# A change to a kernel

A Trainium2 kernel in raw Bass. Each change is traced through the code before it is run; then its result is given, and at the end why.

## The inputs

The reference program's inputs, by name, type and shape:

~~~text
L0_attn_a_x: float32 [8, 1024, 128]
L0_attn_a_Wqkv: float32 [384, 128]
L0_attn_a_bqkv: float32 [384]
L0_attn_a_gq: float32 [128]
L0_attn_a_gk: float32 [128]
L0_attn_a_Wout: float32 [128, 128]
L0_attn_a_bout: float32 [128]
L0_attn_a_gout: float32 [128]
L0_attn_b_time_decay: float32 [128]
L0_attn_b_time_first: float32 [128]
L0_attn_b_time_mix_k: float32 [1, 1, 128]
L0_attn_b_time_mix_v: float32 [1, 1, 128]
L0_attn_b_time_mix_r: float32 [1, 1, 128]
L0_attn_b_Wk: float32 [128, 128]
L0_attn_b_Wv: float32 [128, 128]
L0_attn_b_Wr: float32 [128, 128]
L0_attn_b_Wo: float32 [128, 128]
L0_ffn_Wr: float32 [8, 128]
L0_ffn_br: float32 [8]
L0_ffn_Wl1: float32 [8, 128, 512]
L0_ffn_bl1: float32 [8, 512]
L0_ffn_Wl2: float32 [8, 256, 128]
L0_ffn_bl2: float32 [8, 128]
L0_ffn_biases_N: float32 [8]
~~~

## The kernel

This version passes the check below. Parts that the changes do not touch are left out, as marked.

~~~python
from contextlib import ExitStack
import concourse.bass as bass
from concourse import mybir
F32 = mybir.dt.float32
F32R = mybir.dt.float32r
BF16 = mybir.dt.bfloat16
I32 = mybir.dt.int32
U32 = mybir.dt.uint32
ALU = mybir.AluOpType
ACT = mybir.ActivationFunctionType
AX = mybir.AxisListType
P = 128
BATCH, SEQ, D = 8, 1024, 128
TOKENS = BATCH * SEQ
TPC = 4
CHUNK = TPC * P
HALVES = SEQ // CHUNK
# ... lines 18 to 20 left out
NE, TOPK, HID = 8, 2, 256
HCH = HID // P
ROW_W = D + 2
NO_RESULT = TOKENS * TOPK
# ... lines 25 to 33 stand in the diff
LN_EPS, RMS_EPS, LIN_EPS = 1e-5, 1.1920929e-07, 1e-6
NO_PAST = -1e38
B_QKV, B_OUT = 0, 3 * D
B_ALL = B_OUT + D
K_ID, K_TRI, K_BLOCK = 0, P, 2 * P
# ... lines 39 to 46 left out
def program(nc, x, cosine, sine, consts, w_qkv, w_out, g_qk, g_qk_swapped, g_out, bias_cols, w_router,
            router_rows, w_up, w_down, up_bias, down_bias, channel, w_k, w_v, w_r, w_o, out):
    with ExitStack() as ctx:
        def sb(name, shape, dt=F32):
            return ctx.enter_context(nc.sbuf_tensor(name, shape, dt))
        def sem(name):
            return ctx.enter_context(nc.semaphore(name))
        def sem2(name):
            return [sem(f"{name}{c}") for c in range(HALVES)]
        def dram(name, shape, dt=F32):
            return nc.dram_tensor(name, shape, dt).ap()
# ... lines 58 to 64 stand in the diff
        wout_sb = sb("wout_sb", [P, D])
        wrouter_sb = sb("wrouter_sb", [P, NE])
# ... lines 67 to 73 stand in the diff
        gout_sb = sb("gout_sb", [P, D])
        rope_c = sb("rope_c", [P, SEQ // P, 2 * D])
        rope_s = sb("rope_s", [P, SEQ // P, 2 * D])
# ... lines 77 to 94 left out
        ident = k_sb[:, K_ID:K_ID + P]
# ... lines 96 to 112 left out
        rstd2 = halves("rstd2_", [P, TPC])
        hffn_t = halves("hffn_t", [P, CHUNK])
# ... lines 115 to 121 stand in the diff
        kf, onorm = ([a[:, 1 + c * CHUNK:1 + (c + 1) * CHUNK].rearrange("p (j d) -> p j d", d=D) for c in range(HALVES)]
                     for a in (num, den))
# ... lines 124 to 160 left out
        ntile_i = sb("ntile_i", [P, NE], I32)
# ... lines 162 to 166 left out
        tail_i = sb("tail_i", [P, NE], I32)
        last_row = sb("last_row", [P, 1])
        expert_all = sb("expert_all", [P, LOADED])
# ... lines 170 to 178 stand in the diff
        final_out = xsum + xmid
        hseq = sb("hseq", [P, 1 + SEQ])
        top = sb("top", [P, 1 + SEQ])
# ... lines 182 to 185 left out
        rwkv = squares[:].rearrange("p a j n -> p (a j n)")
        hmix_t = halves("hmix_t", [P, CHUNK])
# ... lines 188 to 200 stand in the diff
                      for a in (hseq, top, num, den) for i in range(HALVES)])
        final_y = back_x + [expo[:, i, :].rearrange("p (m d) -> p m d", d=D) for i in range(2)]
        banks = ctx.enter_context(nc.psum_tensor("banks", [P, 8, CHUNK], F32))
        bank = [banks[:, i, :] for i in range(8)]
        tiles4 = lambda a: a.rearrange("p (j n) -> p j n", j=TPC)
        ps_half = [bank[0], bank[1]]
        ps_small = bank[2]
        ps_vk = bank[3]
        ps_turn = [bank[4], bank[5]]
        ps_qkv = [bank[6], bank[7]]
        ps_den = [ps_turn[c][:, 0:TPC * HEADS].rearrange("p (j h) -> p j h", j=TPC) for c in range(HALVES)]
        ps_score = ps_small[:, 0:BT * NE].rearrange("p (j e) -> p j e", e=NE)
        ps_rank = ps_small[:, 64:64 + BT * NE].rearrange("p (j e) -> p j e", e=NE)
        ps_count = ps_small[:, 128:128 + NE]
        ps_up = [banks[:, 2 * i:2 * i + 2, :].rearrange("p a (h n) -> p (a h) n", n=XROWS) for i in range(2)]
        ps_xt, ps_y = ([a[:, 0:XROWS] for a in bank[i:i + 2]] for i in (4, 6))
        pair = lambda i: banks[:, i:i + 2, :].rearrange("p a n -> p (a n)")
        ps_r = pair(0)
        ps_turn3 = bank[3]
        ps_k, ps_v = pair(4), pair(6)
        consts_in, weights_in, rope_in, experts_in = sem("consts_in"), sem("weights_in"), sem("rope_in"), sem("experts_in")
        bias_in, split_out, rows_in, rows_zero = sem("bias_in"), sem("split_out"), sem("rows_in"), sem("rows_zero")
        dve_step, act_step, place_step = sem("dve_step"), sem("act_step"), sem("place_step")
        setup_done, split_done = sem("setup_done"), sem("split_done")
# ... lines 225 to 227 left out
        qkv_done, qkv_taken, qkdev_ready, qkrstd_ready, rotated_ready = (
            sem("qkv_done"), sem("qkv_taken"), sem2("qkdev_ready"), sem2("qkrstd_ready"), sem2("rotated_ready"))
        kf_ready, qf_ready, qf_turned, qft_ready = sem2("kf_ready"), sem2("qf_ready"), sem2("qf_turned"), sem2("qft_ready")
        vk_ready, state_ready, res_ready = sem("vk_ready"), sem("state_ready"), sem("res_ready")
# ... lines 232 to 236 left out
        score_ready, member_ready, rank_ready = sem("score_ready"), sem("member_ready"), sem("rank_ready")
        place_ready = sem("place_ready")
        queued = sem2("queued")
# ... lines 240 to 252 stand in the diff
        k_ready, v_ready, r_ready = sem("k_ready"), sem("v_ready"), sem("r_ready")
        past_expo, past_ex, now_expo, gap_ready, now_ex, er_ready = (
            sem("past_expo"), sem("past_ex"), sem("now_expo"), sem("gap_ready"), sem("now_ex"), sem("er_ready"))
        ev_ready = sem("ev_ready")
        xold_copied = sem2("xold_copied")
        rwkv_ready, mixed_ready = sem2("rwkv_ready"), sem2("mixed_ready")
        final_in, out_stored = ([sem(f"{name}{i}") for i in range(RING)] for name in ("final_in", "out_stored"))
        final_x_in = sem("final_x_in")
        final_weighted, final_first, final_ready = sem("final_weighted"), sem("final_first"), sem("final_ready")
        block = ctx.enter_context(nc.Block())
# ... lines 263 to 287 stand in the diff
            for c in range(HALVES):
                sp.dma_start(xin[c][:], rows(x, c)).then_inc(x_loaded[c], 16)
            for group, loaded in ((FIRST_USED, consts_in), (ROPE, rope_in), (WEIGHTS, weights_in)):
                for dst, src in group:
                    sp.dma_start(dst, src).then_inc(loaded, 16)
            for c in range(HALVES):
                sp.dma_start(xold[c][:], rows(x, c)).then_inc(xold_loaded[c], 16)
            for dst, src in EXPERTS:
                sp.dma_start(dst, src).then_inc(experts_in, 16)
            def load_results(chunk, dst, loaded):
                rows_of = result_dram[bass.ds(chunk * (CHUNK * TOPK), CHUNK * TOPK), :]
                sp.dma_start(dst.rearrange("p (j k) d -> p j k d", k=TOPK),
                             rows_of.rearrange("(j p k) d -> p j k d", p=P, k=TOPK)).then_inc(loaded, 16)
            def store(c, m, dst, row):
                sp.wait_ge(xres_ready[c], m)
                sp.dma_start(rows(dst, row * HALVES + c), xres[c][:]).then_inc(x_stored[c], 16)
            def tails(f):
                sp.wait_ge(tail_ready, f + 1)
                for e in range(NE):
                    row = sp.value_load(tail_i[0:1, e:e + 1], min_val=0, max_val=NE * REGION - XROWS)
                    sp.dma_start(queue_dram[bass.ds(row, XROWS), :].rearrange("(h p) w -> p h w", p=P),
                                 tail_rows[:, None, :].to_broadcast([P, XPARTS, ROW_W])).then_inc(tails_queued, 16)
            def experts(f):
                tails(f)
                for c in range(HALVES):
                    sp.wait_ge(queued[c], 16 + SCATTERS * BATCH * (f + 1))
                sp.wait_ge(tails_queued, 16 * NE * (f + 1))
                sp.wait_ge(table_ready, f + 1)
# ... lines 316 to 330 stand in the diff
            def next_residual(m):
                for c in range(HALVES):
                    store(c, m, x1_dram, m - 1)
                    sp.dma_start(xold[c][:], rows(x, m * HALVES + c)).then_inc(xold_loaded[c], 16)
            for c in range(HALVES):
                sp.wait_ge(h_ready[c], 1)
                sp.dma_start(xin[c][:], rows(x, HALVES + c)).then_inc(x_loaded[c], 16)
            with sp.Fori(1, BATCH - 1) as m:
                for c in range(HALVES):
                    sp.wait_ge(h_ready[c], m + 1)
                    sp.dma_start(xin[c][:], rows(x, m * HALVES + (HALVES + c))).then_inc(x_loaded[c], 16)
                next_residual(m)
            next_residual(BATCH - 1)
            for c in range(HALVES):
                store(c, BATCH, x1_dram, BATCH - 1)
                sp.wait_ge(x_stored[c], 16 * (BATCH + 1))
                sp.dma_start(xin[c][:], rows(x1_dram, c)).then_inc(x_loaded[c], 16)
            experts(FIRST)
            def load_sums(m):
                for c in range(HALVES):
                    sp.wait_ge(xsum_ready[c], m)
                    sp.dma_start(xin[c][:], rows(x1_dram, m * HALVES + c)).then_inc(x_loaded[c], 16)
                    load_results(m * HALVES + c, back_x[c], results_in[c])
            load_sums(1)
            with sp.Fori(BATCH + 1, 2 * BATCH - 1) as m:
# ... lines 356 to 358 left out
            for c in range(HALVES):
                store(c, 2 * BATCH - 1, x3_dram, BATCH - 2)
# ... lines 361 to 367 stand in the diff
            def load_final(i, chunk):
                load_results(chunk, final_y[i], final_in[i])
            def store_final(i, chunk):
                sp.dma_start(rows(out, chunk), final_out[i][:]).then_inc(out_stored[i], 16)
            for i in range(RING):
                load_final(i, i)
            with sp.Fori(1, CHUNKS // RING) as n:
                for i in range(RING):
                    sp.wait_ge(final_ready, n * RING + (i + 1 - RING))
                    load_final(i, n * RING + i)
                    store_final(i, n * RING + (i - RING))
            for i in range(RING):
                sp.wait_ge(final_ready, CHUNKS - RING + i + 1)
                store_final(i, CHUNKS - RING + i)
            for i in range(RING):
                sp.wait_ge(out_stored[i], 16 * (CHUNKS // RING + 1))
        @block.gpsimd
        def _(pool):
            def scatter(m):
                pool.wait_ge(place_ready, m)
                pool.sem_inc(place_taken, 1)
                for c in range(HALVES):
                    for j in range(TPC):
                        for k in range(TOPK):
                            at = (c * TPC + j) * TOPK + k
                            nc.gpsimd.indirect_dma_start(
# ... lines 394 to 407 stand in the diff
            pool.wait_ge(split_out, 3 * 16)
            pool.wait_ge(rows_zero, 1)
            pool.dma_start(bias_rows[0:3, :], split_dram).then_inc(rows_in, 16)
# ... lines 411 to 420 stand in the diff
            def combine(c, m):
                pool.wait_ge(x_loaded[c], m * 16 + 16 * BATCH)
                pool.wait_ge(weighted[c], m)
                y = back_x[c].rearrange("p (j k) d -> p j k d", k=TOPK)
                nc.gpsimd.tensor_tensor(xsum[c][:], xin[c][:], y[:, :, 0, :], ALU.add).then_inc(first_added[c], 1)
                pool.wait_ge(first_added[c], m)
                nc.gpsimd.tensor_tensor(xsum[c][:], xsum[c][:], y[:, :, 1, :], ALU.add).then_inc(xsum_ready[c], 1)
            def next_sums(m):
                for c in range(HALVES):
                    pool.wait_ge(xold_copied[c], m)
                    pool.wait_ge(h_ready[c], m + BATCH)
                    pool.sem_inc(place_taken, 1)
# ... lines 433 to 443 left out
        def _(act):
# ... lines 445 to 452 left out
            def deviations(c, m, var, moment, dev, ready):
                act.wait_ge(var[c], m)
                nc.scalar.activation(dev[c][:], moment[c][:, :, 1], ACT.Sqrt, bias=ln_eps[:, 0:1]).then_inc(ready[c], 1)
# ... lines 456 to 491 left out
            def attention(done, turned, ahead):
# ... lines 493 to 519 left out
                if done is not None:
                    for c in both:
                        copy_turned(c, done, h2_turned, ps_half[c], hffn_t[c][:], h2t_ready)
                if ahead is not None:
                    for c in both:
                        norms(c, ahead)
            def plan(f):
                if f == FIRST:
                    act.wait_ge(weights_in, 16 * len(WEIGHTS))
                    nc.scalar.activation(exp_decay[:], ch_sb[:, V_DECAY:V_DECAY + 1], ACT.Exp)
                act.wait_ge(gate_in, f + 1)
# ... lines 531 to 562 stand in the diff
                last.then_inc(done, 1)
            def weight(m):
                nc.scalar.activation(gate[:].rearrange("p (j k) -> p j k", k=TOPK),
                                     gate_all[:, bass.ds(m * BT - BT, BT), :], ACT.Copy).then_inc(gate_taken, 1)
                act.wait_ge(gate_taken, m)
                for c in range(HALVES):
                    act.wait_ge(results_in[c], m * 16)
                    weigh(back_x[c], gate[:, c * TPC * TOPK:(c + 1) * TPC * TOPK], weighted[c])
                act.wait_ge(weighted[HALVES - 1], m)
            def weight_final(n):
                nc.scalar.activation(gate4[:].rearrange("p (j k) -> p j k", k=TOPK),
                                     gate_all[:, bass.ds(n * (RING * TPC) - RING * TPC, RING * TPC), :], ACT.Copy).then_inc(gate_taken, 1)
# ... lines 575 to 579 left out
            def way_in(m):
# ... lines 581 to 584 left out
                for c in range(HALVES):
                    act.wait_ge(h_turned[c], m)
                    nc.scalar.activation(hseq[:, 1 + c * CHUNK:1 + (c + 1) * CHUNK], ps_turn3, ACT.Copy).then_inc(ht_ready[c], 1)
            def keep_sums(m, before):
                for c in range(HALVES):
                    act.wait_ge(xsum_ready[c], m)
                    if before is not None:
                        act.wait_ge(mixed_ready[c], before)
                    nc.scalar.activation(xmid[c][:], xsum[c][:], ACT.Copy).then_inc(xold_copied[c], 1)
            def exponentials(m):
                act.wait_ge(past_expo, m)
                nc.scalar.activation(expo[:, 2:4, :], expo[:, 2:4, :], ACT.Exp).then_inc(past_ex, 1)
                act.wait_ge(now_expo, m)
                nc.scalar.activation(expo[:, 0, :], gap, ACT.Relu)
                nc.scalar.activation(expo[:, 1, :], gap, ACT.Relu, scale=-1.0).then_inc(gap_ready, 1)
# ... lines 600 to 648 left out
        def _(pe):
# ... lines 650 to 653 left out
            def bias(dst, column, width, stop):
# ... lines 655 to 706 left out
            def attention(done, turned, ahead):
# ... lines 708 to 712 left out
                if done is not None:
                    for c in both:
                        pe.wait_ge(attn_ready[c], done)
# ... lines 716 to 723 left out
                if ahead is not None:
                    for c in both:
                        pe.wait_ge(h_ready[c], ahead)
# ... lines 727 to 730 left out
                if done is not None:
                    for c in both:
                        turn_for_router(c, done)
                    scores(done)
                if turned is not None:
                    read_state(turned)
                if done is not None:
                    ranks(done)
            def plan(f):
# ... lines 740 to 784 stand in the diff
                    if c:
                        pe.wait_ge(ht_ready[0], m)
                    turn(ps_turn3, hmix[c]).then_inc(h_turned[c], 1)
            def project(dst, i, halves=range(HALVES)):
                for c in halves:
                    part = dst[:, c * CHUNK:(c + 1) * CHUNK]
                    nc.tensor.matmul(part, wnow_sb[:, i, :], hseq[:, 1 + c * CHUNK:1 + (c + 1) * CHUNK], start=True, stop=False)
                    last = nc.tensor.matmul(part, wpast_sb[:, i, :], hseq[:, c * CHUNK:(c + 1) * CHUNK], start=False, stop=True)
# ... lines 793 to 797 left out
            def mixing(m, ahead):
# ... lines 799 to 806 left out
                for c in both:
                    pe.wait_ge(rwkv_ready[c], m - BATCH)
                    for j in range(TPC):
                        tile = slice(c * CHUNK + j * P, c * CHUNK + (j + 1) * P)
                        done = nc.tensor.matmul(tiles4(ps_half[c])[:, j, :], rwkv[:, tile], wo_sb[:], start=False, stop=(j == TPC - 1))
                    done.then_inc(mixed_ready[c], 1)
# ... lines 813 to 847 left out
        def _(dve):
# ... lines 849 to 910 left out
            def choose(m, f):
                at = m * BT - (1 + f * BATCH) * BT
# ... lines 913 to 933 left out
            def place(m):
# ... lines 935 to 939 left out
                nc.vector.tensor_tensor(picked[:], onehot[:], place8[:, :, None, :].to_broadcast([P, BT, TOPK, NE]), ALU.mult).then_inc(place_step, 1)
                dve.wait_ge(place_step, m * PLACE_STEPS - 1)
                nc.vector.tensor_reduce(place_f[:], picked[:], AX.X, ALU.add).then_inc(place_step, 1)
                dve.wait_ge(place_step, m * PLACE_STEPS)
                nc.vector.tensor_copy(place_i[:], place_f[:].rearrange("p j k -> p (j k)")).then_inc(place_ready, 1)
            def plan(f):
# ... lines 946 to 967 left out
                settle(nc.vector.tensor_tensor(row_g, row_f, tile_at[0:1], ALU.add))
                nc.vector.tensor_scalar(tile_row[:], row_g, last_row[0:1, :], None, ALU.min).then_inc(table_ready, 1)
                settle(nc.vector.tensor_reduce(top_all[:], score_all[:], AX.X, ALU.max))
                nc.vector.tensor_tensor(small_a, score_all[:], top_all[:, :, None].to_broadcast([P, TILES, NE]), ALU.subtract).then_inc(gate_in, 1)
                dve.wait_ge(gate_exp, f + 1)
                if f == FIRST:
                    nc.vector.tensor_scalar(w_sb[:], exp_decay[:], -1.0, None, ALU.mult)
                settle(nc.vector.tensor_tensor(big, onehot_all[:], small_a[:, :, None, :].to_broadcast([P, TILES, TOPK, NE]), ALU.mult))
                settle(nc.vector.tensor_reduce(gate_w[:], big, AX.X, ALU.add))
# ... lines 977 to 1033 stand in the diff
                    nc.vector.reciprocal(qk_rstd[c][:], qk_dev[c][:]).then_inc(qkrstd_ready[c], 1)
            def rotate(c, m):
                dve.wait_ge(qkv_taken, m * BT + ((c + 1) * TPC - BT))
                at = slice(c * TPC, (c + 1) * TPC)
                nc.vector.tensor_tensor(rotated[c][:], qkv[c][:, :, 0:2 * D], rope_c[:, at, :], ALU.mult)
                pairs = lambda a: a.rearrange("p j (m r) -> p j m r", r=2)
                a, s, o = pairs(qkv[c][:, :, 0:2 * D]), pairs(rope_s[:, at, :]), pairs(rope2[:])
                for r in range(2):
                    last = nc.vector.tensor_tensor(o[:, :, :, r], a[:, :, :, 1 - r], s[:, :, :, r], ALU.mult)
                settle(last)
                nc.vector.tensor_tensor(rotated[c][:], rotated[c][:], rope2[:], ALU.add).then_inc(rotated_ready[c], 1)
                dve.wait_ge(rotated_ready[c], m)
            def divide(m):
# ... lines 1047 to 1052 left out
                for c in both:
                    need(settled[c])
                    nc.vector.tensor_tensor(heads(attn[c][:]), heads(tiles4(ps_half[c])),
                                            rden[c][:, :, :, None].to_broadcast([P, TPC, HEADS, DH]), ALU.mult).then_inc(attn_ready[c], 1)
            def residual(m):
# ... lines 1058 to 1065 left out
                for c in both:
# ... lines 1067 to 1069 left out
                    nc.vector.tensor_tensor(xres[c][:], onorm[c][:], xold[c][:], ALU.add).then_inc(xres_ready[c], 1)
# ... lines 1071 to 1102 left out
            before, after = slice(0, SEQ), slice(1, 1 + SEQ)
# ... lines 1104 to 1125 left out
            def outputs(row, num_done, den_done):
# ... lines 1127 to 1136 left out
                for c in both:
                    part = slice(c * CHUNK, (c + 1) * CHUNK)
# ... lines 1139 to 1175 left out
            for half in range(2):
                cols = slice(half * D, (half + 1) * D)
# ... lines 1178 to 1183 left out
            for i in range(3):
                nc.vector.tensor_scalar(wnow_sb[:, i, :], wkvr_sb[:, i, :], ch_sb[:, V_MIXK + i:V_MIXK + i + 1], None, ALU.mult)
                nc.vector.tensor_scalar(wpast_sb[:, i, :], wkvr_sb[:, i, :], mix_left[:, i:i + 1], None, ALU.mult)
# ... lines 1187 to 1192 left out
            for c in range(HALVES):
# ... lines 1194 to 1199 stand in the diff
            with dve.Fori(1, BATCH - 1) as m:
                attention(m, m + 1, m + 2)
            attention(BATCH - 1, BATCH, None)
            attention(BATCH, None, None)
            plan(FIRST)
            experts(FIRST)
# ... lines 1206 to 1219 left out
            for chunk in range(CHUNKS):
# ... lines 1221 to 1230 left out
                nc.vector.tensor_tensor(final_out[i][:], final_out[i][:], y[:, :, 1, :], ALU.add).then_inc(final_ready, 1)
def kernel(**inputs):
# ... lines 1233 to 1240 left out
    at = lambda name: a["L0_attn_a_" + name]
# ... lines 1242 to 1250 left out
    part, feature = np.arange(P), np.arange(D)
# ... lines 1252 to 1285 left out
~~~

## The check

Each version is built for the chip and then run in the instruction-level simulator with its race detector on. The run must end, and the outputs must be finite and agree with the reference within bounds. A version can fail by a data race, a semaphore race, a deadlock, NaN or inf, wrong values, a read of memory that it has not written, or a refusal by the build. The simulator fills memory that was never written with NaN and refuses most reads of bytes that still belong to an earlier tile.

## Change 1, to the kernel above

~~~diff
--- before.py
+++ after.py
@@ -25,9 +25,13 @@
 XPARTS = 2
 XROWS = XPARTS * P
 REGION = TOKENS + XROWS
-STEP = 8
+STEP = 12
 XTILES = -(-(TOKENS * TOPK // XROWS + NE - 1) // STEP) * STEP
-LOADED = XTILES + STEP
+SLOTS = 6
+LOADED = XTILES
+ROUNDS = XTILES // STEP
+WSLOTS = 4
+GSLOTS = 3
 RES_W = D + HEADS
 BT = HALVES * TPC
 RING = 4
@@ -58,7 +62,7 @@
         x1_dram = dram("x1_dram", [TOKENS, D])
         x3_dram = dram("x3_dram", [TOKENS, D])
         queue_dram = dram("queue_dram", [NE * REGION, ROW_W])
-        result_dram = dram("result_dram", [NO_RESULT + P + STEP, D])
+        result_dram = dram("result_dram", [NO_RESULT + P + SLOTS, D])
         split_dram = dram("split_dram", [3, B_ALL], BF16)
         k_sb = sb("k_sb", [P, K_ALL])
         wqkv_sb = sb("wqkv_sb", [P, 3 * D])
@@ -67,7 +71,6 @@
         up_bias_sb = sb("up_bias_sb", [P, NE * 2 * HCH])
         down_bias_sb = sb("down_bias_sb", [P, NE * D])
         rows_sb = sb("rows_sb", [P, 2 * NE])
-        up_hi = sb("up_hi", [P, NE * 2 * HID], F32R)
         wdown_sb = sb("wdown_sb", [P, NE * HCH * D])
         gqk_sb = sb("gqk_sb", [P, 2 * D])
         gqks_sb = sb("gqks_sb", [P, 2 * D])
@@ -115,7 +118,7 @@
         qkv = halves("qkv", [P, TPC, 3 * D + 1])
         with nc.sbuf_tensor("rotated0", [P, TPC, 2 * D], F32) as rotated0, nc.sbuf_tensor("rotated1", [P, TPC, 2 * D], F32) as rotated1:
             rotated = [rotated0, rotated1]
-        tile_up = [sb(f"tile_up{i}", [P, 2, 2 * HID], F32R) for i in range(2)]
+        tile_up = [sb(f"tile_up{i}", [P, 2 * HID]) for i in range(WSLOTS)]
         rope2 = sb("rope2", [P, TPC, 2 * D])
         num = sb("num", [P, 1 + SEQ])
         den = sb("den", [P, 1 + SEQ])
@@ -170,9 +173,9 @@
         row_f, row_g = (out_squares[:].rearrange("p j n -> p (j n)")[0:1, i * LOADED:(i + 1) * LOADED] for i in range(2))
         tile_row = sb("tile_row", [1, LOADED], I32)
         tile_expert = sb("tile_expert", [1, LOADED], I32)
-        xtile = [sb(f"xtile{i}", [P, XPARTS, ROW_W]) for i in range(STEP)]
-        result_row = [sb(f"result_row{i}", [P, XPARTS], I32) for i in range(STEP)]
-        ytile = [sb(f"ytile{i}", [P, XPARTS, D]) for i in range(STEP)]
+        xtile = [sb(f"xtile{i}", [P, XPARTS, ROW_W]) for i in range(SLOTS)]
+        result_row = [sb(f"result_row{i}", [P, XPARTS], I32) for i in range(SLOTS)]
+        ytile = [sb(f"ytile{i}", [P, XPARTS, D]) for i in range(SLOTS)]
         back_x = [qkv[c][:].rearrange("p j n -> p (j n)")[:, 0:TPC * TOPK * D].rearrange("p (m d) -> p m d", d=D) for c in range(HALVES)]
         gate = sb("gate", [P, BT * TOPK])
         gate4 = sb("gate4", [P, RING * TPC * TOPK])
@@ -188,13 +191,10 @@
         qf, attn = halves("qf", [P, TPC, D]), halves("attn", [P, TPC, D])
         qf_t, attn_t = halves("qf_t", [P, CHUNK]), halves("attn_t", [P, CHUNK])
         pair2 = lambda name, shape, dt: [sb(f"{name}{i}", shape, dt) for i in range(2)]
-        xt_parts = pair2("xt_parts", [P, 2, XROWS], F32R)
-        gated = pair2("gated", [P, HCH, XROWS], F32)
+        xt = pair2("xt", [P, XROWS], F32)
+        gated = [sb(f"gated{i}", [P, HCH, XROWS]) for i in range(GSLOTS)]
         tile_bias = [sb(f"tile_bias{i}", [P, 2 * HCH]) for i in range(STEP)]
-        with nc.sbuf_tensor("expo", [P, 4, SEQ], F32) as expo:
-            pass
-        up_lo = sb("up_lo", [P, NE * 2 * HID], F32R)
-        up_raw = expo[:].rearrange("p a n -> p (a n)")
+        expo = sb("expo", [P, 4, SEQ])
         final_x = ([a.rearrange("p (j d) -> p j d", d=D) for t in (rope_c, rope_s) for a in
                     (t[:].rearrange("p j n -> p (j n)")[:, i * CHUNK:(i + 1) * CHUNK] for i in range(TPC))]
                    + [a[:, 1 + i * CHUNK:1 + (i + 1) * CHUNK].rearrange("p (j d) -> p j d", d=D)
@@ -240,13 +240,13 @@
         seen_ready, count_ready, tail_ready, tails_queued = (
             sem("seen_ready"), sem("count_ready"), sem("tail_ready"), sem("tails_queued"))
         table_ready, gate_in, gate_exp = sem("table_ready"), sem("gate_in"), sem("gate_exp")
-        xtile_in = [sem(f"xtile_in{i}") for i in range(STEP)]
-        hi_ready, lo_ready = sem("hi_ready"), sem("lo_ready")
-        xhi_ready, xlo_ready = sem("xhi_ready"), sem("xlo_ready")
+        xtile_in = [sem(f"xtile_in{i}") for i in range(SLOTS)]
+        xt_ready, bias_ready = sem("xt_ready"), sem("bias_ready")
+        tile_up_in = [sem(f"tile_up_in{i}") for i in range(WSLOTS)]
         xtile_turned, up_ready, silu_ready, gated_ready = (
             sem("xtile_turned"), sem("up_ready"), sem("silu_ready"), sem("gated_ready"))
-        wlo_ready, whi_ready, y_ready, ytile_ready = sem("wlo_ready"), sem("whi_ready"), sem("y_ready"), sem("ytile_ready")
-        y_stored = [sem(f"y_stored{i}") for i in range(STEP)]
+        y_ready, ytile_ready = sem("y_ready"), sem("ytile_ready")
+        y_stored = [sem(f"y_stored{i}") for i in range(SLOTS)]
         results_in, place_taken = sem2("results_in"), sem("place_taken")
         gates_ready, gate_taken, weighted, first_added, xsum_ready = (
             sem("gates_ready"), sem("gate_taken"), sem2("weighted"), sem2("first_added"), sem2("xsum_ready"))
@@ -263,25 +263,26 @@
         def rows(dram_ap, chunk):
             return dram_ap[bass.ds(chunk * CHUNK, CHUNK), :].rearrange("(j p) d -> p j d", p=P)
         FIRST, SECOND = 0, 1
-        N_TURN, N_WEIGHTS, N_UP, N_GATE, N_BACK = (XTILES + ahead for ahead in (3, 2, 1, 1, 0))
         PLACE_STEPS = 3
         SCATTERS = 16 * TPC * TOPK
         def read(engine, entries, largest):
             return nc.values_load_multi_w_load_instructions(
                 entries, engines=[engine], min_val=0, max_val=largest,
                 skip_runtime_bounds_check_because="the table's entries are clamped where they are made")[1]
-        def round_of(t, i, before, dmas=1):
-            if isinstance(t, int):
-                return (t // STEP + 1 + before) * (16 * dmas)
-            return (t - i % STEP) * (16 * dmas // STEP) + 16 * dmas * (1 + before)
-        def stored_before(t, i, f):
-            return round_of(t, i, f * (XTILES // STEP) - 1, XPARTS) + 16
+        LAST = ROUNDS - 1
+        GATED_FIRST, YTILE_FIRST = 1, 2
+        def done(f, t):
+            return t + (1 + f * XTILES)
+        def loaded(f, n, slots, at):
+            return n * (16 * (STEP // slots)) + 16 * (f * (XTILES // slots) + at // slots + 1)
+        def stored_before(f, n, at):
+            return n * (16 * XPARTS * (STEP // SLOTS)) + 16 * (XPARTS * (f * (XTILES // SLOTS) + at // SLOTS) + 1)
         FIRST_USED = [(k_sb[:], consts), (wqkv_sb[:], w_qkv)]
         ROPE = [(cos_sb, cosine), (sin_sb, sine), (gqk_sb[:], g_qk), (gqks_sb[:], g_qk_swapped)]
         WEIGHTS = [(wout_sb[:], w_out), (wrouter_sb[:], w_router), (rows_sb[:], router_rows), (up_bias_sb[:], up_bias), (down_bias_sb[:], down_bias), (gout_sb[:], g_out),
                    (ch_sb[:], channel), (wkvr_sb[:, 0, :], w_k), (wkvr_sb[:, 1, :], w_v), (wkvr_sb[:, 2, :], w_r),
                    (wo_sb[:], w_o)]
-        EXPERTS = [(up_raw, w_up), (wdown_sb[:], w_down)]
+        EXPERTS = [(wdown_sb[:], w_down)]
         @block.sync
         def _(sp):
             sp.dma_start(bias_sb[:], bias_cols).then_inc(bias_in, 16)
@@ -316,15 +317,18 @@
                 def load(t, i):
                     row = sp.value_load(tile_row[0:1, bass.ds(t, 1)], min_val=0, max_val=NE * REGION - XROWS)
                     sp.dma_start(xtile[i][:], queue_dram[bass.ds(row, XROWS), :].rearrange("(h p) w -> p h w", p=P)).then_inc(xtile_in[i], 16)
-                for t in range(STEP):
+                for t in range(SLOTS):
                     load(t, t)
-                with sp.Fori(0, XTILES // STEP) as n:
+                def reload(n, i):
+                    sp.wait_ge(gated_ready, done(f, n * STEP + i) + GATED_FIRST)
+                    load(n * STEP + (i + SLOTS), i % SLOTS)
+                with sp.Fori(0, LAST) as n:
                     for i in range(STEP):
-                        sp.wait_ge(gated_ready, n * STEP + (i + 1 + f * N_GATE))
-                        load(n * STEP + (i + STEP), i)
-                for i in range(STEP):
-                    sp.wait_ge(xtile_in[i], 16 * (LOADED // STEP) * (f + 1))
-                    sp.wait_ge(y_stored[i], 16 * (XPARTS * (XTILES // STEP) * (f + 1) + 1))
+                        reload(n, i)
+                for i in range(STEP - SLOTS):
+                    reload(LAST, i)
+                for i in range(SLOTS):
+                    sp.wait_ge(y_stored[i], 16 * (XPARTS * (XTILES // SLOTS) * (f + 1) + 1))
                 if f == FIRST:
                     for c in range(HALVES):
                         load_results(c, back_x[c], results_in[c])
@@ -361,7 +365,6 @@
             for c in range(HALVES):
                 store(c, 2 * BATCH, x3_dram, BATCH - 1)
                 sp.wait_ge(x_stored[c], 16 * (2 * BATCH + 1))
-            sp.dma_start(up_raw, w_up).then_inc(experts_in, 16)
             for chunk in range(CHUNKS):
                 sp.dma_start(final_x[chunk], rows(x3_dram, chunk)).then_inc(final_x_in, 16)
             experts(SECOND)
@@ -394,14 +397,14 @@
                                 queue_dram, bass.IndirectOffsetOnAxis(ap=place_i[:, at:at + 1], axis=0),
                                 hffn[c][:, j, :], None).then_inc(queued[c], 16)
             def experts(f):
-                with pool.Fori(0, XTILES // STEP) as n:
+                with pool.Fori(0, ROUNDS) as n:
                     for i in range(STEP):
-                        pool.wait_ge(ytile_ready, n * STEP + (i + 1 + f * N_BACK))
+                        pool.wait_ge(ytile_ready, done(f, n * STEP + i) + YTILE_FIRST)
                         pool.sem_inc(place_taken, 1)
                         for h in range(XPARTS):
                             nc.gpsimd.indirect_dma_start(
-                                result_dram, bass.IndirectOffsetOnAxis(ap=result_row[i][:, h:h + 1], axis=0),
-                                ytile[i][:, h, :], None, bounds_check=NO_RESULT - 1, oob_is_err=False).then_inc(y_stored[i], 16)
+                                result_dram, bass.IndirectOffsetOnAxis(ap=result_row[i % SLOTS][:, h:h + 1], axis=0),
+                                ytile[i % SLOTS][:, h, :], None, bounds_check=NO_RESULT - 1, oob_is_err=False).then_inc(y_stored[i % SLOTS], 16)
             pool.wait_ge(split_done, 1)
             for i in range(3):
                 pool.dma_start(split_dram[i, :].rearrange("(p n) -> p n", p=P), bias_parts[:, i, :]).then_inc(split_out, 16)
@@ -411,10 +414,8 @@
             pool.wait_ge(setup_done, 1)
             for c in range(HALVES):
                 pool.dma_start(queue_dram[bass.ds((c + 1) * REGION - 1, 1), :], tail_rows[0:1, :]).then_inc(queued[c], 16)
-            for i in range(STEP):
+            for i in range(SLOTS):
                 pool.dma_start(result_dram[bass.ds(NO_RESULT + P + i, 1), :], tail_rows[0:1, 0:D]).then_inc(y_stored[i], 16)
-            pool.wait_ge(experts_in, 16 * len(EXPERTS))
-            nc.gpsimd.tensor_copy(up_hi[:], up_raw).then_inc(hi_ready, 1)
             with pool.Fori(1, BATCH + 1) as m:
                 scatter(m)
             experts(FIRST)
@@ -531,32 +532,39 @@
                 nc.scalar.activation(small_a, small_a, ACT.Exp).then_inc(gate_exp, 1)
             def experts(f):
                 def silu_up(t, i):
-                    act.wait_ge(up_ready, t + (2 + f * N_UP))
-                    at = (i + 1) % 2
+                    act.wait_ge(bias_ready, done(f, t))
+                    act.wait_ge(up_ready, done(f, t))
                     for h in range(HCH):
-                        last = nc.scalar.activation(gated[at][:, h, :], ps_up[at][:, h, :], ACT.Silu, bias=tile_bias[(i + 1) % STEP][:, h:h + 1])
+                        last = nc.scalar.activation(gated[i % GSLOTS][:, h, :], ps_up[i % 2][:, h, :], ACT.Silu, bias=tile_bias[i % STEP][:, h:h + 1])
                     last.then_inc(silu_ready, 1)
-                def split_x(t, i):
-                    act.wait_ge(xtile_turned, t + (4 + f * N_TURN))
-                    nc.scalar.activation(xt_parts[(i + 3) % 2][:, 0, :], ps_xt[(i + 3) % 2], ACT.Copy).then_inc(xhi_ready, 1)
-                def weights(t, i, e):
-                    nc.scalar.activation(tile_up[i % 2][:, 0, :], up_hi[:, bass.ds(e * (2 * HID), 2 * HID)].bitcast(F32), ACT.Copy).then_inc(whi_ready, 1)
+                def empty_x(t, i):
+                    act.wait_ge(xtile_turned, done(f, t))
+                    nc.scalar.activation(xt[i % 2][:], ps_xt[i % 2], ACT.Copy).then_inc(xt_ready, 1)
+                def weights(i, e):
+                    nc.scalar.dma_start(tile_up[i % WSLOTS][:], w_up[:, bass.ds(e * (2 * HID), 2 * HID)]).then_inc(tile_up_in[i % WSLOTS], 16)
+                def steps(n, left):
+                    first = n * STEP
+                    e = read(mybir.EngineType.Activation, tile_expert[0:1, bass.ds(first + 2 + WSLOTS, min(STEP, left - 2 - WSLOTS))], NE - 1)
+                    for i in range(STEP):
+                        if i + 2 < left:
+                            silu_up(first + i + 2, i + 2)
+                        if i + 2 + WSLOTS < left:
+                            weights(i + 2 + WSLOTS, e[i])
+                        if i + 4 < left:
+                            empty_x(first + i + 4, i + 4)
                 act.wait_ge(table_ready, f + 1)
-                act.wait_ge(lo_ready, f + 1)
-                e = read(mybir.EngineType.Activation, tile_expert[0:1, 0:2], NE - 1)
-                for t in range(-3, 0):
-                    if t + 2 >= 0:
-                        weights(t, t, e[t + 2])
-                    if t + 1 >= 0:
-                        silu_up(t, t)
-                    split_x(t, t)
-                with act.Fori(0, XTILES // STEP) as n:
-                    first = n * STEP
-                    e = read(mybir.EngineType.Activation, tile_expert[0:1, bass.ds(first + 2, STEP)], NE - 1)
-                    for i in range(STEP):
-                        weights(first + i, i, e[i])
-                        silu_up(first + i, i)
-                        split_x(first + i, i)
+                e = read(mybir.EngineType.Activation, tile_expert[0:1, 0:2 + WSLOTS], NE - 1)
+                for t in range(WSLOTS):
+                    weights(t, e[t])
+                empty_x(0, 0)
+                empty_x(1, 1)
+                for t in range(2):
+                    silu_up(t, t)
+                    weights(t + WSLOTS, e[t + WSLOTS])
+                    empty_x(t + 2, t + 2)
+                with act.Fori(0, LAST) as n:
+                    steps(n, 2 * STEP)
+                steps(LAST, STEP)
             def weigh(y, g, done, first=0, step=1):
                 for at in range(first, TPC * TOPK, step):
                     last = nc.scalar.activation(y[:, at, :], y[:, at, :], ACT.Copy, scale=g[:, at:at + 1])
@@ -740,45 +748,49 @@
                 pe.wait_ge(seen_ready, (f + 1) * BATCH)
                 nc.tensor.matmul(ps_count, ones_bf[:], seen[:], start=True, stop=True).then_inc(count_ready, 1)
             def experts(f):
-                def up(t, i):
-                    pe.wait_ge(xlo_ready, t + (2 + f * N_TURN))
-                    pe.wait_ge(whi_ready, t + (2 + f * N_WEIGHTS))
-                    pe.wait_ge(wlo_ready, t + (2 + f * N_WEIGHTS))
-                    at = (i + 1) % 2
+                def up(n, i):
+                    t = n * STEP + i
+                    pe.wait_ge(xt_ready, done(f, t))
+                    pe.wait_ge(tile_up_in[i % WSLOTS], loaded(f, n, WSLOTS, i))
+                    if not (isinstance(t, int) and t < 2):
+                        pe.wait_ge(gated_ready, done(f, t - 2) + GATED_FIRST)
                     for h in range(2 * HCH):
-                        cols = slice(h * P, (h + 1) * P)
-                        hi, lo = (tile_up[at][:, part, cols] for part in range(2))
-                        nc.tensor.matmul(ps_up[at][:, h, :], hi, xt_parts[at][:, 0, :], start=True, stop=False)
-                        nc.tensor.matmul(ps_up[at][:, h, :], hi, xt_parts[at][:, 1, :], start=False, stop=False)
-                        last = nc.tensor.matmul(ps_up[at][:, h, :], lo, xt_parts[at][:, 0, :], start=False, stop=True)
+                        last = nc.tensor.matmul(ps_up[i % 2][:, h, :], tile_up[i % WSLOTS][:, h * P:(h + 1) * P], xt[i % 2][:],
+                                                start=True, stop=True)
                     last.then_inc(up_ready, 1)
-                def turn_x(t, i):
-                    slot = (i + 3) % STEP
-                    pe.wait_ge(xtile_in[slot], round_of(t + 3, i + 3, f * (LOADED // STEP)))
+                def turn_x(n, i):
+                    pe.wait_ge(xtile_in[i % SLOTS], loaded(f, n, SLOTS, i))
                     for part in range(XPARTS):
-                        last = nc.tensor.transpose(ps_xt[(i + 3) % 2][:, part * P:(part + 1) * P], xtile[slot][:, part, 0:D], ident)
+                        last = nc.tensor.transpose(ps_xt[i % 2][:, part * P:(part + 1) * P], xtile[i % SLOTS][:, part, 0:D], ident)
                     last.then_inc(xtile_turned, 1)
-                def down(t, i, e):
-                    pe.wait_ge(gated_ready, t + (1 + f * N_GATE))
+                def down(n, i, e):
+                    t = n * STEP + i
+                    pe.wait_ge(gated_ready, done(f, t) + GATED_FIRST)
+                    pe.wait_ge(ytile_ready, done(f, t - 2) + YTILE_FIRST)
                     for part in range(XPARTS):
                         tokens = slice(part * P, (part + 1) * P)
                         y = ps_y[i % 2][:, part * D:(part + 1) * D]
                         for h in range(HCH):
-                            last = nc.tensor.matmul(y, gated[i % 2][:, h, tokens], wdown_sb[:, bass.ds(e * (HCH * D) + h * D, D)],
+                            last = nc.tensor.matmul(y, gated[i % GSLOTS][:, h, tokens], wdown_sb[:, bass.ds(e * (HCH * D) + h * D, D)],
                                                     start=(h == 0), stop=(h == HCH - 1))
                     last.then_inc(y_ready, 1)
+                def steps(n, left):
+                    e = read(mybir.EngineType.PE, tile_expert[0:1, bass.ds(n * STEP, STEP)], NE - 1)
+                    for i in range(STEP):
+                        if i + 2 < left:
+                            up(n, i + 2)
+                        if i + 4 < left:
+                            turn_x(n, i + 4)
+                        down(n, i, e[i])
                 pe.wait_ge(table_ready, f + 1)
-                for t in range(-3, 0):
-                    if t + 1 >= 0:
-                        up(t, t)
-                    turn_x(t, t)
-                with pe.Fori(0, XTILES // STEP) as n:
-                    first = n * STEP
-                    e = read(mybir.EngineType.PE, tile_expert[0:1, bass.ds(first, STEP)], NE - 1)
-                    for i in range(STEP):
-                        up(first + i, i)
-                        down(first + i, i, e[i])
-                        turn_x(first + i, i)
+                turn_x(0, 0)
+                turn_x(0, 1)
+                for t in range(2):
+                    up(0, t)
+                    turn_x(0, t + 2)
+                with pe.Fori(0, LAST) as n:
+                    steps(n, 2 * STEP)
+                steps(LAST, STEP)
             def turn_in(m):
                 for c in range(HALVES):
                     pe.wait_ge(h_ready[c], m)
@@ -977,57 +989,47 @@
                 settle(nc.vector.tensor_tensor(gate_sum[:], gate_w[:, :, 0], gate_w[:, :, 1], ALU.add))
                 settle(nc.vector.reciprocal(gate_sum[:], gate_sum[:]))
                 nc.vector.tensor_tensor(gate_all[:], gate_w[:], gate_sum[:, :, None].to_broadcast([P, TILES, TOPK]), ALU.mult).then_inc(gates_ready, 1)
-                if f == FIRST:
-                    dve.wait_ge(hi_ready, 1)
-                else:
-                    dve.wait_ge(experts_in, 16 * (len(EXPERTS) + 1))
-                nc.vector.tensor_tensor(up_lo[:], up_raw, up_hi[:].bitcast(F32), ALU.subtract).then_inc(lo_ready, 1)
             def experts(f):
-                def place_rows(t, i):
-                    slot = (i + 2) % STEP
-                    dve.wait_ge(xtile_in[slot], round_of(t + 2, i + 2, f * (LOADED // STEP)))
-                    dve.wait_ge(y_stored[slot], stored_before(t + 2, i + 2, f))
-                    nc.vector.scalar_tensor_tensor(result_row[slot][:], xtile[slot][:, :, D + 1], expert_all[:, bass.ds(t + 2, 1)],
+                def place_rows(n, i):
+                    slot = i % SLOTS
+                    dve.wait_ge(xtile_in[slot], loaded(f, n, SLOTS, i))
+                    dve.wait_ge(y_stored[slot], stored_before(f, n, i))
+                    nc.vector.scalar_tensor_tensor(result_row[slot][:], xtile[slot][:, :, D + 1], expert_all[:, bass.ds(n * STEP + i, 1)],
                                                    xtile[slot][:, :, D], ALU.is_equal, ALU.add)
-                def gate(t, i):
-                    dve.wait_ge(silu_ready, t + (2 + f * N_UP))
-                    at = (i + 1) % 2
+                def take_bias(i, e):
+                    nc.vector.tensor_copy(tile_bias[i % STEP][:], up_bias_sb[:, bass.ds(e * (2 * HCH), 2 * HCH)]).then_inc(bias_ready, 1)
+                def gate(n, i):
+                    dve.wait_ge(silu_ready, done(f, n * STEP + i))
                     for h in range(HCH):
-                        last = nc.vector.scalar_tensor_tensor(gated[at][:, h, :], ps_up[at][:, HCH + h, :],
-                                                              tile_bias[(i + 1) % STEP][:, HCH + h:HCH + h + 1], gated[at][:, h, :], ALU.add, ALU.mult)
+                        last = nc.vector.scalar_tensor_tensor(gated[i % GSLOTS][:, h, :], ps_up[i % 2][:, HCH + h, :],
+                                                              tile_bias[i % STEP][:, HCH + h:HCH + h + 1], gated[i % GSLOTS][:, h, :], ALU.add, ALU.mult)
                     last.then_inc(gated_ready, 1)
-                def split_x(t, i, e):
-                    nc.vector.tensor_copy(tile_bias[(i + 3) % STEP][:], up_bias_sb[:, bass.ds(e * (2 * HCH), 2 * HCH)])
-                    dve.wait_ge(xhi_ready, t + (4 + f * N_TURN))
-                    at = (i + 3) % 2
-                    nc.vector.tensor_tensor(xt_parts[at][:, 1, :], ps_xt[at], xt_parts[at][:, 0, :].bitcast(F32),
-                                            ALU.subtract).then_inc(xlo_ready, 1)
-                def weights(t, i, e):
-                    nc.vector.tensor_copy(tile_up[i % 2][:, 1, :], up_lo[:, bass.ds(e * (2 * HID), 2 * HID)].bitcast(F32)).then_inc(wlo_ready, 1)
-                def add_bias(t, i, e):
-                    dve.wait_ge(y_ready, t + (1 + f * N_BACK))
-                    dve.wait_ge(y_stored[i], stored_before(t, i, f))
-                    nc.vector.tensor_tensor(ytile[i][:], ps_y[i % 2].rearrange("p (h d) -> p h d", d=D),
+                def add_bias(n, i, e):
+                    dve.wait_ge(y_ready, done(f, n * STEP + i))
+                    dve.wait_ge(y_stored[i % SLOTS], stored_before(f, n, i))
+                    nc.vector.tensor_tensor(ytile[i % SLOTS][:], ps_y[i % 2].rearrange("p (h d) -> p h d", d=D),
                                             down_bias_sb[:, bass.ds(e * D, D)][:, None, :].to_broadcast([P, XPARTS, D]), ALU.add).then_inc(ytile_ready, 1)
+                def steps(n, left):
+                    e = read(mybir.EngineType.DVE, tile_expert[0:1, bass.ds(n * STEP, min(STEP + 4, left))], NE - 1)
+                    for i in range(STEP):
+                        if i + 2 < left:
+                            gate(n, i + 2)
+                        add_bias(n, i, e[i])
+                        if i + 3 < left:
+                            place_rows(n, i + 3)
+                        if i + 4 < left:
+                            take_bias(i + 4, e[i + 4])
                 dve.wait_ge(table_ready, f + 1)
-                dve.wait_ge(lo_ready, f + 1)
-                e = read(mybir.EngineType.DVE, tile_expert[0:1, 0:3], NE - 1)
-                for t in range(-3, 0):
-                    if t + 2 >= 0:
-                        place_rows(t, t)
-                        weights(t, t, e[t + 2])
-                    if t + 1 >= 0:
-                        gate(t, t)
-                    split_x(t, t, e[t + 3])
-                with dve.Fori(0, XTILES // STEP) as n:
-                    first = n * STEP
-                    e = read(mybir.EngineType.DVE, tile_expert[0:1, bass.ds(first, STEP + 3)], NE - 1)
-                    for i in range(STEP):
-                        place_rows(first + i, i)
-                        weights(first + i, i, e[i + 2])
-                        gate(first + i, i)
-                        add_bias(first + i, i, e[i])
-                        split_x(first + i, i, e[i + 3])
+                e = read(mybir.EngineType.DVE, tile_expert[0:1, 0:4], NE - 1)
+                for t in range(4):
+                    take_bias(t, e[t])
+                for t in range(3):
+                    place_rows(0, t)
+                for t in range(2):
+                    gate(0, t)
+                with dve.Fori(0, LAST) as n:
+                    steps(n, 2 * STEP)
+                steps(LAST, STEP)
             def invert_norms(m):
                 for c in both:
                     dve.wait_ge(qkdev_ready[c], m)
@@ -1194,6 +1196,8 @@
                 dve.sem_inc(x_stored[c], 16)
             for i in range(RING):
                 dve.sem_inc(out_stored[i], 16)
+            dve.sem_inc(gated_ready, GATED_FIRST)
+            dve.sem_inc(ytile_ready, YTILE_FIRST)
             begin()
             attention(None, 1, 2)
             begin()
~~~

### Trace

1. The diff in order.
 - Constants: `STEP` 8→12, `SLOTS`=6, `WSLOTS`=4, `GSLOTS`=3, `LOADED = XTILES`, `ROUNDS`.
 - `result_dram` gets `SLOTS` spare rows. `up_hi` is dropped.
 - `tile_up` becomes four `[P, 512]` F32 buffers. `xtile`, `result_row` and `ytile` go to six slots. `xt` replaces `xt_parts`, and `gated` has three slots.
 - `expo` is kept alone, and `up_lo` and `up_raw` are dropped.
 - Semaphores: `xt_ready`, `bias_ready` and `tile_up_in` are added; the hi/lo family is removed.
 - New helpers are `done` and `loaded`, and `stored_before` is rewritten. `EXPERTS` holds only `wdown_sb`.
 - SP: `reload`, and the `w_up` reload is removed. Pool: the scatter uses new slots, and the `experts_in` wait and `up_hi` copy are removed.
 - ACT: `weights` becomes a DMA, with `empty_x` and `silu_up` rewritten. PE: `up`, `turn_x` and `down` are rewritten.
 - DVE: the `up_lo` subtraction is removed, and `place_rows`, `take_bias`, `gate` and `add_bias` are reordered. Setup increments `gated_ready` by 1 and `ytile_ready` by 2.

2. Counts. 16384/256 + 7 = 71, rounded up to 12s gives `XTILES` = 72, `ROUNDS` = 6, `LAST` = 5. `Fori(0, LAST)` runs n = 0..4.
 - SP loads 6 + 60 + 6 = 72 tiles. The last is 5·12 + 5 + 6 = 71, inside `tile_row`.
 - ACT's table read at n=4 starts at 54 and takes 12 entries. At `LAST` it starts at 66 and takes 6, ending at 71.
 - DVE reads 16 entries at n=4 (48..63) and 12 at `LAST`. `e[i + 4]` reaches e[15] in the loop and e[11] at the end.
 All are within 72.

3. Do the slot semaphores agree with the loads?
 - For t = 12n+at, `loaded(f,n,6,at)` is 16(12f + 2n + at//6 + 1). Tile 0 needs 16, tile 18 (n=1, at=6) needs 64, and tile 71 (n=5, at=11) needs 192. Slot 5 receives twelve loads, which is 192.
 - For four slots it is 16(18f + 3n + at//4 + 1). Tile 71 needs 288 = 18 loads.
 - `stored_before` for tile 0 is 16, which the setup store supplies. Tile 6 needs 48: that store plus two scatters of tile 0.
 These close.

4. Can `xtile` be overwritten early? `reload` waits for `gated_ready >= done(f,t) + 1`, so tile 0 needs 2, which is the initial 1 plus gate(0). On DVE `place_rows(t)` is issued at step t−3 (or in the prologue) and `gate(t)` at step t−2. The Trainium skill calls VectorE's queue strict FIFO. `gate(t)` also follows silu, up, `xt_ready` and `xtile_turned`, so PE's transposes have read the slot. It closes.

5. PSUM. `ps_up` uses banks 0–1 and 2–3, `ps_xt` 4 and 5, `ps_y` 6 and 7.
 - `up(t)` waits for gate(t−2); tile 2 needs `gated_ready` 2.
 - `turn_x(t)` follows `up(t-2)`, which waited for `xt_ready` of t−2, so ACT has emptied the bank.
 - `down(t)` needs `ytile_ready` of t−2+1+2: tile 0 needs 1 and tile 1 needs 2, both met by the initial 2; tile 2 needs 3, after add_bias(0). Tile 71 needs 72, after add_bias(69).
 No pair of engines meets in a bank in these lines.

6. ACT's and PE's SBUF buffers.
 - `xt[t%2]`: `empty_x(t)` follows `silu_up(t-2)`, whose `up_ready` wait proves PE read the old contents.
 - `tile_up[t%4]`: `weights(i+6)` follows the wait for up(i+2), four tiles earlier, so the DMA overwrites consumed weights.
 - `gated[t%3]`: PE issues `down(t-3)` before `up(t)`, and the skill says matmuls complete in program order. `up_ready` for t therefore covers the old reader.

7. Is `tile_bias` read stale? `take_bias` increments `bias_ready`, ACT's `silu_up` waits for `done(f,t)`, and `gate(t)` waits for `silu_ready`. That also orders DVE's own write before its read. Reuse is twelve tiles apart and follows gate(t−12). It closes.

8. Could the loops lock? At step i, DVE's gate(i+2) needs up(i+2), which needs gate(i) and `empty_x(i+2)`, both earlier. `turn_x(i+4)` needs a load released by gate(i−2). `place_rows(i+3)` needs the scatter of tile i−3, after add_bias(i−3). Every edge points backwards. The prologue needs only the six initial loads.

9. Space and aliases. `tile_up` is 4·2048 = 8192 bytes, as the old 2·4096 was, so it takes the freed `rotated` space (2·4096) exactly. The DMA into it follows `table_ready`, which DVE raises after `attention(BATCH, None, None)`. The left-out readers of `rotated` are not shown. Dropping `up_hi` saves 16 KiB, and fewer tile slots save more. `w_up` at `e*512`, 512 wide, matches the 4096-wide layout, and a DMA from ACT is legal.

10. Which waits left with the removed blocks? Before, Pool did `pool.wait_ge(experts_in, 16 * len(EXPERTS))`, with both `w_up` and `w_down` in the list. Then came `hi_ready`, DVE's wait for it, `lo_ready`, ACT's wait for that, `whi_ready`, and PE's `up`, ahead of `down`. That chain put the `wdown_sb` load before `down` read it.

11. Does something else now cover `wdown_sb`? `EXPERTS = [(wdown_sb[:], w_down)]` is still issued by SP with `.then_inc(experts_in, 16)`. Both printed waits on `experts_in` are deleted: Pool's, and DVE's `16 * (len(EXPERTS) + 1)`. `down` waits only for `gated_ready` and `ytile_ready`, and PE's `experts` begins with `table_ready`. The new `tile_up_in` counts the `w_up` DMAs, not this one. ACT's `weights_in` wait covers the `WEIGHTS` list, which lacks `wdown_sb`.

12. Could SP's later loads order it? The later increments of `x_loaded`, and those of `xtile_in`, come from other DMAs issued after it. The Trainium skill says completion is not FIFO per issuing engine, and only a DMA's own full semaphore count shows its data landed. Elapsed time through attention makes arrival likely but is no edge. No printed line orders this write before `nc.tensor.matmul(y, gated..., wdown_sb[...])`. Left-out engine preambles could hold a wait; none is printed.

13. Weighing. The slot rotation, counts, banks and aliases close as far as shown. The remaining fault is the unwaited `wdown_sb` load against the first `down`. Its bytes would probably be right by then, so NaN or wrong values are less likely than a report of the unordered pair. The forecast is a data race on `wdown_sb`, with doubt left by the unseen lines and by whether the detector treats one queue as ordered.

Verdict before the run: it fails with a data race (chance of passing: 27 in 100).

### Result

The version passed the check. It also gave the right result on a Trainium2 chip.

## Why change 1 passed

A near version failed with a data race:

~~~text
PsumBankConflict: PSUM bank conflict (core 0): PE WRITE(banks) and the earlier Activation READ(banks) both use PSUM bank 6, partitions 0-31, and nothing orders them: the earlier instruction is Activation instruction #519 and engine PE is only synchronized with Activation instructions through #512.
Prior Instruction I-2411 : ACT Activation wait:S[xtile_turned]>=1 out=[dt.float32@xt0_set:[[256, 128], [1, 256]]] in=[dt.float32@banks_set+3072:[[4096, 128], [1, 256]], 0, 1, 0] func=ActivationFunctionType.Copy  update:S[xt_ready]++1
[cut]
~~~

From that version to this one (the hunks that bear on the fault; 5 others are left out):

~~~diff
--- before.py
+++ after.py
@@ -213,6 +213,6 @@
         ps_rank = ps_small[:, 64:64 + BT * NE].rearrange("p (j e) -> p j e", e=NE)
         ps_count = ps_small[:, 128:128 + NE]
-        ps_up = [banks[:, 2 * i:2 * i + 2, :].rearrange("p a (h n) -> p (a h) n", n=XROWS) for i in range(UPS)]
-        ps_xt, ps_y = ([bank[b][:, i * XROWS:(i + 1) * XROWS] for i in range(2)] for b in (6, 7))
+        ps_up = [banks[:, 2 * i:2 * i + 2, :].rearrange("p a (h n) -> p (a h) n", n=XROWS) for i in range(2)]
+        ps_xt, ps_y = ([a[:, 0:XROWS] for a in bank[i:i + 2]] for i in (4, 6))
         pair = lambda i: banks[:, i:i + 2, :].rearrange("p a n -> p (a n)")
         ps_r = pair(0)
@@ -753,8 +753,8 @@
                     pe.wait_ge(xt_ready, done(f, t))
                     pe.wait_ge(tile_up_in[i % WSLOTS], loaded(f, n, WSLOTS, i))
-                    if not (isinstance(t, int) and t < UPS):
-                        pe.wait_ge(gated_ready, done(f, t - UPS) + GATED_FIRST)
+                    if not (isinstance(t, int) and t < 2):
+                        pe.wait_ge(gated_ready, done(f, t - 2) + GATED_FIRST)
                     for h in range(2 * HCH):
-                        last = nc.tensor.matmul(ps_up[i % UPS][:, h, :], tile_up[i % WSLOTS][:, h * P:(h + 1) * P], xt[i % 2][:],
+                        last = nc.tensor.matmul(ps_up[i % 2][:, h, :], tile_up[i % WSLOTS][:, h * P:(h + 1) * P], xt[i % 2][:],
                                                 start=True, stop=True)
                     last.then_inc(up_ready, 1)
~~~

The place most easily broken is the transposed tile's PSUM bank. The prologue issues `turn_x(0, 0)` and `turn_x(0, 1)` back to back, while ACT's `empty_x(0, 0)` waits only for `xtile_turned` 1. PE may therefore write tile 1 while ACT reads tile 0.

`ps_xt, ps_y = ([a[:, 0:XROWS] for a in bank[i:i + 2]] for i in (4, 6))` makes this safe: tile 0 is in bank 4 and tile 1 in bank 5. Bank 4 returns with `turn_x(0, 2)`, issued after `up(0, 0)`, which waits for `xt_ready` 1.

The near version made `UPS` pairs of `ps_up` (the value is not printed; three, on banks 0–5, is likely) and put both halves of `ps_xt` in bank 6. Its message shows ACT reading offset 3072 = 6·512 into `xt0` with `xtile_turned>=1`, against an unordered PE write to bank 6. That write is likely `turn_x(0, 1)`; the message does not name it.

The message names the shared bank and partitions 0-31, and the Trainium skill's PSUM page gives the rule: two engines conflict by bank and 32-partition quadrant, even at disjoint columns. With two `ps_up` pairs, `up` must wait for gate t−2, and it does: `pe.wait_ge(gated_ready, done(f, t - 2) + GATED_FIRST)`.

The trace in hindsight. Step 12 went wrong: "Could SP's later loads order it?" was answered no from "completion is not FIFO per issuing engine". The DMA page of the Trainium skill illustrates that with a later DMA on fewer engines than the earlier one. It also says that a semaphore increment lands only after every earlier write from that SDMA engine.

SP issues the `wdown_sb` load first. The later `xtile` loads have 128 partitions outermost on both sides, so k = 16 and every engine posts. `pe.wait_ge(xtile_in[i % SLOTS], loaded(f, n, SLOTS, i))` precedes `down` on PE, so by that rule the weights have landed. The page still advises waiting on the first DMA's own semaphore, and whether the detector credits this same path is not shown; likely it, or another edge, ordered the pair.

Step 11 lists the printed waits correctly, but steps 12 and 13 took a removed wait for a removed order, and step 13's forecast of a data race on `wdown_sb` was wrong. Step 5 had the banks right, but for `ps_xt` it tested only reuse of a bank, not the back-to-back prologue writes. The other counts hold.

To carry over. When a rewrite deletes a DMA's own wait, check whether a later load on the same queue and on all the same SDMA engines is still waited for before the reader. When double buffers move in PSUM, check that the two halves lie in different banks.
